# A change to a kernel

A Trainium2 kernel in raw Bass. Each change is traced through the code before it is run; then its result is given, and at the end why.

## The inputs

From the reference program:

~~~python
kernel_name = 'mk_gnn_resnorm_d4_gnn_r32_14f152'
~~~

The reference program's inputs, by name, type and shape:

~~~text
x: float32 [3125, 96]
src: int32 [103125]
dst: int32 [103125]
edge_attr_96: float32 [103125, 96]
L0_gnn_W_self: float32 [96, 96]
L0_gnn_W_neigh: float32 [96, 96]
L0_gnn_b: float32 [96]
L1_gnn_Wq: float32 [96, 96]
L1_gnn_bq: float32 [96]
L1_gnn_Wk: float32 [96, 96]
L1_gnn_bk: float32 [96]
L1_gnn_We: float32 [96, 96]
L1_gnn_be: float32 [96]
L1_gnn_Wv: float32 [96, 96]
L1_gnn_bv: float32 [96]
L2_gnn_weight: float32 [96, 96]
L2_gnn_bias: float32 [96]
L3_gnn_W_lin: float32 [96, 96]
L3_gnn_b_lin: float32 [96]
L3_gnn_W_root: float32 [96, 96]
L3_gnn_b_root: float32 [96]
~~~

## The kernel

This version passes the check below. Parts that the changes do not touch are left out, as marked.

~~~python
import concourse.bass as bass
from concourse import mybir
from contextlib import ExitStack
def residual_gnn_kernel(nc, x_in, src_in, dst_in, ea_in, w_self, w_neigh, w_kvq, w_edge, w_gcn, w_lin_root, out, n_nodes, n_edges):
    fp32, bf16, i32 = mybir.dt.float32, mybir.dt.bfloat16, mybir.dt.int32
    fp16, u8 = mybir.dt.float16, mybir.dt.uint8
    ALU, ACT, AX = mybir.AluOpType, mybir.ActivationFunctionType, mybir.AxisListType.X
    P = 128
    D = 96
    H = 8
    HD = D // H
    NB = x_in.shape[0] // P
    NR = NB * P
    NT = src_in.shape[1]
    G = 5
    CG = 6
    CT = G * CG
    C = NT // CT
    HT = CT // 2
    KV_RING = 3
    USED0 = KV_RING + 1
    QSCALE = float(HD) ** -0.5
    PAD_DST = 1 << 20
    LAST_BASE = NR - P
    PASSES_MAX = (n_nodes - 1) // P + 1
    NH = (n_nodes + P - 1) // P
# ... lines 27 to 32 stand in the diff
    with ctx:
        def sb(name, shape, dt=fp32):
            return ctx.enter_context(nc.sbuf_tensor(name, shape, dt))
        def pb(name, shape, dt=fp32):
            return ctx.enter_context(nc.psum_tensor(name, shape, dt))
        def sem(name):
            return ctx.enter_context(nc.semaphore(name))
        kv_tab = nc.dram_tensor("kv_tab", [NR, 2 * D], fp32, kind="Internal").ap()
        q_tab = nc.dram_tensor("q_tab", [NR, 3 * D], bf16, kind="Internal").ap()
        t2_tab = nc.dram_tensor("t2_tab", [NR, D], fp32, kind="Internal").ap()
        t3_tab = nc.dram_tensor("t3_tab", [NR, D], fp32, kind="Internal").ap()
        WA = D + 1
        WT = D + H
        sums = {0: nc.dram_tensor("sum0", [NR, WA], fp32, kind="Internal").ap(),
                1: nc.dram_tensor("sum1", [NR, WT], fp32, kind="Internal").ap(),
                2: nc.dram_tensor("sum2", [NR, WA], fp32, kind="Internal").ap(),
                3: nc.dram_tensor("sum3", [NR, WA], fp32, kind="Internal").ap()}
        tables = {0: x_in, 2: t2_tab, 3: t3_tab}
        def rows(ap):
            return ap.rearrange("(b p) d -> p b d", p=P)
        ident = sb("ident", [P, P])
# ... lines 54 to 58 left out
        ones = sb("ones", [P, P])
# ... lines 60 to 72 left out
        dst_all = sb("dst_all", [P, NT], i32)
        dst_f = sb("dst_f", [P, NT])
# ... lines 75 to 86 left out
        xa = sb("xa", [P, NB, D])
        ya = sb("ya", [P, NB, D])
        agg = sb("agg", [P, NB, WT])
        sq = agg[:, :, 0:D]
        stat = sb("stat", [P, 4, NB])
        outdeg = sb("outdeg", [P, NB])
        indeg = sb("indeg", [P, NB])
        dinv_out = sb("dinv_out", [P, NB])
        dinv_in = sb("dinv_in", [P, NB])
        parts = sb("parts", [P, NB, 3 * D + 2], bf16)
# ... lines 97 to 103 stand in the diff
            at += n
            return area[:, at - n:at]
        kv = carve(KV_RING * G * 2 * D).rearrange("p (r g d) -> p r g d", r=KV_RING, g=G)
        oh = carve(2 * G * P).rearrange("p (u g n) -> p u g n", u=2, g=G)
        ea = carve(KV_RING * G * P).rearrange("p (r n) -> p r n", r=KV_RING)
        prod = carve(2 * G * D).rearrange("p (u n) -> p u n", u=2)
        r3 = area[:, (KV_RING * 2 * D + 2 * P) * G:][:, 0:NB * D].rearrange("p (b d) -> p b d", d=D)
        block_b = area[:, 0:NH * P].bitcast(bf16).rearrange("p (u h n) -> p u h n", u=2, h=NH)
        BR = 4
# ... lines 113 to 115 left out
        w_self_t = sb("w_self_t", [D + 1, D])
        w_neigh_t = sb("w_neigh_t", [D, D])
        w_kvq_t = sb("w_kvq_t", [D + 1, 3 * D])
# ... lines 119 to 126 stand in the diff
        q_land = sb("q_land", [P, 3 * D], bf16)
        q_win = sb("q_win", [P, 3 * D], bf16)
# ... lines 129 to 135 stand in the diff
        Q_ps = [bank[2], bank[3]]
        T_ps = [bank[4][:, :].bitcast(bf16), bank[5][:, :].bitcast(bf16)]
# ... lines 138 to 143 stand in the diff
        s_ident = sem("ident_ready")
        s_identb = sem("identb_ready")
# ... lines 146 to 151 left out
        d_go, d_cv, d_ca, d_mm, d_ea, d_st, d_ev = (sem("dense_parts"), sem("dense_block_dve"), sem("dense_block_act"),
# ... lines 153 to 155 left out
        d_parts = sem("dense_dve_step")
# ... lines 157 to 159 left out
        class Agg:
            def __init__(self, k):
# ... lines 162 to 170 left out
                self.go = sem(n + "table_ready")
                self.step = sem(n + "dve_step")
        L = {k: Agg(k) for k in range(4)}
        A = L[1]
        A.q_ready, A.qwin = sem("L1_q_loaded"), sem("L1_q_window")
        A.ea_ready = [sem(f"L1_ea_ready{i}") for i in range(KV_RING)]
        A.e_done, A.ohT_ps, A.ohT_sb, A.q_done = sem("L1_e"), sem("L1_ohT_ps"), sem("L1_ohT_sb"), sem("L1_q")
        A.oh32, A.t1, A.t2, A.red, A.sc, A.exp, A.seg = (sem("L1_oh32"), sem("L1_t1"), sem("L1_t2"), sem("L1_red"),
# ... lines 179 to 186 stand in the diff
        sums_loaded = [sem(f"sums{k}_loaded") for k in range(4)]
        def passes(eng):
# ... lines 189 to 201 left out
        def _(sp):
# ... lines 203 to 209 left out
            for k in range(4):
                w = sums[k].shape[1]
                sp.dma_start(sums[k].rearrange("(p b) d -> p (b d)", p=P),
                             agg[:, :, :].rearrange("p b d -> p (b d)")[:, 0:NB * w]).then_inc(s_zeroed, 16)
            npass = passes(sp)
            def load_idx(a, it, c, h):
                sp.wait_ge(a.used, it * CG + h * (CG // 2) + 1)
                sp.dma_start(idx[:, h, :], src_in[:, bass.ds(c * CT + h * HT, HT)]).then_inc(a.idx_ready[h], 16)
            def aggregate(k):
                a = L[k]
                with sp.Fori(0, npass) as p:
                    with sp.Fori(0, C) as c:
                        it = sp.snap(p * C + c)
                        for h in range(2):
# ... lines 224 to 230 stand in the diff
                        it = sp.snap(p * C + c)
                        load_idx(a, it, c, 0)
                        b = sp.value_load(base_i[0:1, bass.ds(c + 1, 1)], min_val=0, max_val=LAST_BASE)
                        sp.wait_ge(a.qwin, it + 1)
                        sp.dma_start(q_land[:, :], q_tab[bass.ds(b, P), :]).then_inc(a.q_ready, 16)
                        for g in range(CG):
# ... lines 237 to 239 left out
                            sp.dma_start(ea[0:D, g % KV_RING, :],
                                         ea_in[:, bass.ds(c * (CT * P) + g * (G * P), G * P)]
                                         ).then_inc(a.ea_ready[g % KV_RING], 16)
            def load_sums(k, w):
                sp.wait_ge(sums_whole[k], 1)
                sp.dma_start(agg[:, :, 0:w], rows(sums[k])).then_inc(sums_loaded[k], 16)
            bad = load_bad(sp)
# ... lines 247 to 257 stand in the diff
                sp.wait_ge(s_t2, 1)
                sp.dma_start(rows(t2_tab), ya[:, :, :]).then_inc(s_tab2, 16)
                sp.wait_ge(s_tab2, 16)
                sp.sem_inc(L[2].go, 1)
                aggregate(2)
                load_sums(2, WA)
            with sp.If(bad):
                sp.wait_ge(s_t3, 1)
                sp.dma_start(rows(t3_tab), ya[:, :, :]).then_inc(s_tab3, 16)
                sp.wait_ge(s_tab3, 16)
                sp.sem_inc(L[3].go, 1)
                aggregate(3)
# ... lines 270 to 278 stand in the diff
            nc.gpsimd.iota(iota_i[:, :], [[1, P]], base=0, channel_multiplier=0).then_inc(s_pool, 1)
            nc.gpsimd.iota(key_i[:, :], [[1, KEYS]], base=0, channel_multiplier=0).then_inc(s_pool, 1)
            pool.wait_ge(s_pool, 1)
# ... lines 282 to 294 stand in the diff
                        it = pool.snap(p * C + c)
                        for g in range(CG):
# ... lines 297 to 323 left out
        def _(act):
# ... lines 325 to 339 left out
            def dense(m):
                def convert(b, u):
                    act.wait_ge(d_mm, b + (m * NH + 1))
# ... lines 343 to 351 stand in the diff
                        convert(i * 2 + (u + 1), 1 - u)
# ... lines 353 to 374 stand in the diff
                act.wait_ge(s_sqrt_in, roots[0])
                nc.scalar.activation(ap, ap, ACT.Sqrt).then_inc(s_sqrt, 1)
            dense(0)
            bad = load_bad(act)
# ... lines 379 to 387 stand in the diff
                    act.wait_ge(a.q_ready, (it + 1) * 16)
                    act.wait_ge(a.q_done, it * CG + 2)
                    nc.scalar.copy(q_win[:, :], q_land[:, :]).then_inc(a.qwin, 1)
                    for g in range(CG):
# ... lines 392 to 394 left out
                        nc.scalar.copy(ohT[:, u, :, :].rearrange("p g n -> p (g n)"), T_ps[u][:, 0:G * P]).then_inc(a.ohT_sb, 1)
# ... lines 396 to 403 left out
                    nc.scalar.copy(flush[:, 0:WT], acc[:, 0:WT]).then_inc(a.flush_ready, 1)
            root(dinv_out[:, :])
            root(stat[:, 2, :])
            with act.If(bad):
                act.nop()
            with act.Else():
# ... lines 410 to 416 stand in the diff
                dense(2)
            root(stat[:, 2, :])
        @block.tensor
        def _(pe):
            pe.wait_ge(s_ident, 1)
            pe.wait_ge(s_prep, 4)
            for m in range(2):
                last = nc.tensor.transpose(bank[m][0:C, 0:P], cmin[:, m * C:(m + 1) * C], ident[:, :])
            last.then_inc(s_prep_pe, 1)
            pe.wait_ge(s_prep, 8)
            for m in range(2):
                last = nc.tensor.transpose(bank[2 + m][:, 0:C], cwide[:, m, :], ident[0:C, 0:C])
# ... lines 429 to 443 left out
            with pe.Fori(0, BC // (2 * BR)) as i:
                for w in range(2 * BR):
                    window(i * (2 * BR) + w, w)
# ... lines 447 to 452 stand in the diff
                    pe.wait_ge(d_cv, n + 1)
                    pe.wait_ge(d_ev, n + 1)
                    for h in range(NH):
                        last = nc.tensor.matmul(N_o[u][:, 0:ONE + 1], block_b[:, u, h, :], parts[:, h, 0:ONE + 1],
                                                start=(h == 0), stop=(h == NH - 1))
                    last.then_inc(d_mm, 1)
                with pe.Fori(0, NH // 2) as i:
                    for u in range(2):
                        product(i * 2 + u, u)
                product(NH - 1, 0)
            def out_degrees():
# ... lines 464 to 466 left out
                with pe.Fori(0, NT // (2 * G)) as i:
                    for u in range(2):
                        pe.wait_ge(s_deg_oh, i * 2 + u + 2)
                        for j in range(G):
                            last = nc.tensor.matmul(bank[7][:, 0:NB], oh_b[:, u, j, :], oh_hi[:, u, j, :],
# ... lines 472 to 474 left out
            def aggregate(k):
                a = L[k]
                with pe.Fori(0, npass) as p:
                    with pe.Fori(0, C) as c:
                        it = pe.snap(p * C + c)
                        pe.wait_ge(a.flush_ready, p * (C + 1) + c + 1)
                        for g in range(CG):
                            r = g % KV_RING
                            pe.wait_ge(a.gathered[r], (it * 2 + g // KV_RING + 1) * (16 * G))
                            pe.wait_ge(a.oh_ready, it * CG + g + 1)
                            for j in range(G):
# ... lines 486 to 510 stand in the diff
            bad = load_bad(pe)
# ... lines 512 to 519 stand in the diff
                pe.wait_ge(a.used, n + USED0 + 1)
                pe.wait_ge(a.oh32, n + 3)
                for j in range(G):
                    last = nc.tensor.matmul(acc[:, 0:WT], oh[:, g % 2, j, :], msg[:, g % 2, j, :],
                                            start=(g == 0 and j == 0), stop=(g == CG - 1 and j == G - 1))
                last.then_inc(a.seg, 1)
            with pe.Fori(0, npass) as p:
                with pe.Fori(0, C) as c:
                    it = pe.snap(p * C + c)
                    for g in range(CG):
# ... lines 530 to 532 left out
                        for j in range(G):
                            last = nc.tensor.transpose(T_ps[u][:, j * P:(j + 1) * P], oh_b[:, u, j, :], ident_b[:, :])
# ... lines 535 to 545 left out
                        for j in range(G):
                            for part in range(3):
                                last = nc.tensor.matmul(Q_ps[u][:, j * D:(j + 1) * D], ohT[:, u, j, :],
                                                        q_win[:, part * D:(part + 1) * D],
                                                        start=(part == 0), stop=(part == 2))
                        last.then_inc(a.q_done, 1)
# ... lines 552 to 556 left out
            with pe.If(bad):
                out_degrees()
            with pe.If(bad):
# ... lines 560 to 567 stand in the diff
                dense(2)
        @block.vector
        def _(dve):
            class Steps:
                def __init__(self, s, base=0):
                    self.s, self.n, self.base = s, 0, base
                def __call__(self, ins):
                    self.n += 1
                    ins.then_inc(self.s, 1)
# ... lines 577 to 583 stand in the diff
            V.sem_inc(A.e_done, KV_RING)
            V.sem_inc(A.qwin, 1)
            V.sem_inc(b_wr, BR)
            V.sem_inc(b_mm, BR)
            for s_ in (d_mm, d_ev):
                V.sem_inc(s_, 2)
            for s_ in (A.oh32, A.ohT_ps, A.ohT_sb, A.q_done, A.t1, A.t2, A.seg):
                V.sem_inc(s_, 2)
            prep = Steps(s_prep)
# ... lines 593 to 617 left out
            prep(V.tensor_copy(iota_f[:, :], iota_i[:, :]))
            prep(V.tensor_copy(iota_h[:, :], key_i[:, :]))
            prep(V.memset(zero_b[:, :], 0.0))
# ... lines 621 to 627 stand in the diff
            prep(V.memset(first_i[:, :], 0))
            prep(V.tensor_copy(first_i[:, 0:BC], first_f[:, :]))
            prep(V.tensor_tensor(key[:, :].rearrange("p (c t) -> p c t", t=BT),
# ... lines 631 to 640 left out
            prep(V.tensor_scalar(dst_f[:, :], key[:, :], float(SW), float(PAD_DST), ALU.is_ge, ALU.mult))
            prep(V.tensor_tensor(dst_f[:, :], dst_f[:, :], key[:, :], ALU.add))
            prep(V.tensor_scalar(key[:, :], key[:, :], 0.0, float(PAD_DST), ALU.is_lt, ALU.mult))
# ... lines 644 to 649 stand in the diff
            def window_onehots(c, w):
# ... lines 651 to 654 left out
                for t in range(BT):
                    last = V.tensor_scalar(key_oh[:, w % BR, t, :], iota_h[:, :], key[:, bass.ds(c * BT + t, 1)], None,
                                           ALU.is_equal)
                last.then_inc(b_oh, 1)
# ... lines 659 to 669 left out
            def split(src, rest, st):
                st(V.tensor_copy(parts[:, :, HIGH:HIGH + D], src))
                st(V.tensor_tensor(rest, src, parts[:, :, HIGH:HIGH + D], ALU.subtract))
# ... lines 673 to 683 stand in the diff
                def evict(b, u):
                    n = b + m * NH
# ... lines 686 to 695 stand in the diff
                        evict(i * 2 + u, u)
                evict(NH - 1, 0)
                dve.wait_ge(d_ev, (m + 1) * NH + 2)
            def out_degrees():
# ... lines 700 to 702 left out
                V.sem_inc(s_deg_oh, 1)
                V.sem_inc(s_deg_mm, 2)
                with dve.Fori(0, NT // (2 * G)) as i:
                    for u in range(2):
                        dve.wait_ge(s_deg_mm, i * 2 + u + 1)
                        onehot(oh_b[:, u, :, :], P, lo_f, (i * 2 + u) * G)
                        onehot(oh_hi[:, u, :, :], NB, slot, (i * 2 + u) * G).then_inc(s_deg_oh, 1)
                dve.wait_ge(s_deg_mm, NT // G + 2)
                st(V.tensor_scalar(outdeg[:, :], bank[7][:, 0:NB], 1.0, None, ALU.max))
            npass = passes(dve)
            def start_pass_state(k):
                a = L[k]
                st = Steps(a.step)
                st(V.tensor_copy(slot[:, :], slot0[:, :]))
                st(V.tensor_copy(base_f[:, :], base0[0:1, :]))
# ... lines 718 to 731 stand in the diff
                dve.wait_ge(a.flushed, (p * (C + 1) + c + 1) * 16)
                V.tensor_copy(flush[:, 0:w], acc[:, 0:w]).then_inc(a.flush_ready, 1)
            def aggregate(k):
                a = L[k]
                pass_state = start_pass_state(k)
                pass_state(V.memset(kv[:, :, :, D:WA], 1.0))
                V.sem_inc(a.go, 1)
                with dve.Fori(0, npass) as p:
                    open_pass(k, p)
                    with dve.Fori(0, C) as c:
                        it = dve.snap(p * C + c)
                        for g in range(CG):
                            dve.wait_ge(a.used, it * CG + g + KV_RING)
                            onehot(oh[:, g % 2, :, :], P, slot, c * CT + g * G).then_inc(a.oh_ready, 1)
                        dve.wait_ge(a.used, (it + 1) * CG + USED0)
                        copy_window(a, p, c, it, WA)
                    close_pass(k, p)
            roots = [0]
            def root(ins):
# ... lines 751 to 784 stand in the diff
            V.tensor_copy(bad_i[:, :], bad_f[:, :]).then_inc(s_bad, 1)
            bad = load_bad(dve)
            with dve.If(bad):
                aggregate(0)
                dve.wait_ge(sums_loaded[0], 16)
            st(V.tensor_scalar(indeg[:, :], agg[:, :, D:WA].rearrange("p b o -> p (b o)"), 1.0, None, ALU.max))
            root(V.tensor_copy(dinv_in[:, :], indeg[:, :]))
# ... lines 792 to 812 stand in the diff
                dve.wait_ge(a.gathered[r], (it * 2 + g // KV_RING + 1) * (16 * G))
                pr = prod[:, u, :].rearrange("p (g d) -> p g d", g=G)
                V.tensor_tensor(pr, kv[:, r, :, 0:D], E_ps[u][:, 0:G * D].rearrange("p (g d) -> p g d", g=G),
                                ALU.mult).then_inc(a.t1, 1)
            def reduce_scores(it, g):
# ... lines 818 to 820 left out
                V.tensor_tensor(prod[:, u, :], prod[:, u, :], Q_ps[u][:, 0:G * D], ALU.mult).then_inc(a.t2, 1)
# ... lines 822 to 862 left out
            dve.wait_ge(sums_loaded[1], 16)
            with dve.If(bad):
                out_degrees()
            root(V.tensor_scalar(dinv_out[:, :], outdeg[:, :], 1.0, None, ALU.max))
# ... lines 867 to 900 stand in the diff
    import numpy as np
# ... lines 902 to 904 left out
    P, NR, NT, E, N = 128, 26 * 128, 810, 103125, 3125
# ... lines 906 to 936 left out
~~~

## The check

Each version is built for the chip and then run in the instruction-level simulator with its race detector on. The run must end, and the outputs must be finite and agree with the reference within bounds. A version can fail by a data race, a semaphore race, a deadlock, NaN or inf, wrong values, a read of memory that it has not written, or a refusal by the build. The simulator fills memory that was never written with NaN and refuses most reads of bytes that still belong to an earlier tile. The race detector takes semaphore waits and drains, with what follows from them, as order. Queue order serves between TensorE's matmuls and transposes, except in the row-tile case below; on another engine it does not order a compute instruction's write after an earlier compute instruction's read, whatever the distance. It also counts as data races, when nothing orders them, two engines on one PSUM bank and 32-partition quadrant, reads included; two matmuls from different row tiles of one tiling mode into one bank and quadrant; and two Pool instructions in which different Q7 cores both read or both write the same 16 partitions, the cores being counted from each operand's start partition. A wait on an engine's compute instruction covers its earlier compute instructions. Most reads of SBUF or PSUM bytes last written under another tensor's name are refused, padding included.

## Change 1, to the kernel above

~~~diff
--- before.py
+++ after.py
@@ -27,6 +27,7 @@
     SW = 16
     BT = 3
     BC = NT // BT
+    NP = NB // 2
     KEYS = NH * SW
     ACT_H = 15
     ctx = ExitStack()
@@ -97,7 +98,7 @@
         MID, LOW, HIGH, ONE = 0, D, 2 * D, 3 * D
         counts = sb("counts", [P, NH, NH * P], u8)
         area = sb("area", [P, NB * 3 * D])
-        kvq = area[:, :].rearrange("p (b d) -> p b d", d=3 * D)
+        kv_new = area[:, 0:NB * 2 * D].rearrange("p (b d) -> p b d", d=2 * D)
         at = 0
         def carve(n):
             nonlocal at
@@ -119,8 +120,9 @@
         w_edge_t = sb("w_edge_t", [D + 1, D])
         w_gcn_t = sb("w_gcn_t", [D + 1, D])
         w_lr_t = sb("w_lr_t", [D + 1, 2 * D])
-        xs = sb("xs", [P, 2, 2 * D])
-        xT = sb("xT", [D + 1, 2, 2 * P])
+        xs = sb("xs", [P, 2, 4, D])
+        xT = sb("xT", [D + 1, 2, 4 * P])
+        bn = sb("bn", [P, NB, 6])
         idx = sb("idx", [P, 2, HT], i32)
         oh_b = sb("oh_b", [P, 2, G, P], bf16)
         ohT = sb("ohT", [P, 2, G, P], bf16)
@@ -129,7 +131,7 @@
         sc = sb("sc", [P, 2, G * H])
         msg = sb("msg", [P, 2, G, WT])
         flush = sb("flush", [P, WT])
-        lo_f = sb("lo_f", [P, NT])
+        lo_f = dst_f
         oh_hi = sb("oh_hi", [P, 2, G, NB], bf16)
         bank = [pb(f"bank{i}", [P, 512]) for i in range(8)]
         E_ps = [bank[0], bank[1]]
@@ -138,6 +140,7 @@
         acc = bank[6]
         N_t = [bank[0], bank[1]]
         N_o = [bank[2], bank[3]]
+        N_2 = [bank[4], bank[5]]
         s_in_x, s_in_e, s_in_w, s_zeroed = sem("in_x"), sem("in_e"), sem("in_w"), sem("zeroed")
         s_zeros = sem("zeros_ready")
         s_pool = sem("pool_step")
@@ -179,8 +182,13 @@
                                                          sem("L1_scores"), sem("L1_exp"), sem("L1_segment"))
         n_go, n_staged, n_tr, n_xT = sem("node_input"), sem("node_staged"), sem("node_transposed"), sem("node_xT")
         n_mm, n_ev, n_step = sem("node_product"), sem("node_evicted"), sem("node_dve_step")
+        n_ea, n_bn, n_split = sem("node_evicted_act"), sem("node_statistics"), sem("node_split_step")
+        s_kv_stored, s_q_stored = sem("kv_rows_stored"), sem("q_rows_stored")
+        s_pool_split, d_free = sem("pool_split_step"), sem("dense_area_free")
+        d_tail, s_scaled = sem("dense_residual"), sem("edge_sums_scaled")
+        SPLIT = 5
         s_sqrt_in, s_sqrt = sem("sqrt_input"), sem("sqrt_done")
-        s_kvq, s_t2, s_t3, s_final = sem("kvq_ready"), sem("t2_ready"), sem("t3_ready"), sem("final_ready")
+        s_t2, s_t3, s_final = sem("t2_ready"), sem("t3_ready"), sem("final_ready")
         s_stored = sem("stored")
         s_waited = sem("waited")
         sums_whole = [sem(f"sums{k}_whole") for k in range(4)]
@@ -224,7 +232,7 @@
                             load_idx(a, it, c, h)
             def attention():
                 a = A
-                sp.wait_ge(a.go, 2)
+                sp.wait_ge(a.go, 1)
                 with sp.Fori(0, npass) as p:
                     wait_alone(sp, a.pass_ready, p + 1)
                     with sp.Fori(0, C) as c:
@@ -247,11 +255,13 @@
             with sp.If(bad):
                 aggregate(0)
                 load_sums(0, WA)
-            sp.wait_ge(s_kvq, 1)
-            sp.dma_start(rows(kv_tab), kvq[:, :, 0:2 * D]).then_inc(s_stored, 16)
-            sp.dma_start(rows(q_tab), parts[:, :, 0:3 * D]).then_inc(s_stored, 16)
-            sp.wait_ge(s_stored, 32)
-            sp.sem_inc(L[1].go, 1)
+            with sp.Fori(0, NP) as i:
+                sp.wait_ge(n_ea, i + 3)
+                sp.dma_start(rows(kv_tab)[:, bass.ds(i * 2, 2), :], kv_new[:, bass.ds(i * 2, 2), :]).then_inc(s_kv_stored, 16)
+                sp.wait_ge(n_split, i * SPLIT + SPLIT)
+                sp.dma_start(rows(q_tab)[:, bass.ds(i * 2, 2), :],
+                             parts[:, bass.ds(i * 2, 2), 0:3 * D]).then_inc(s_q_stored, 16)
+            sp.wait_ge(s_q_stored, 16 * NP)
             attention()
             load_sums(1, WT)
             with sp.If(bad):
@@ -270,9 +280,11 @@
                 load_sums(3, WA)
             sp.wait_ge(s_final, 1)
             full = n_nodes // P
-            sp.dma_start(out[0:full * P, :].rearrange("(b p) d -> p b d", p=P), xa[:, 0:full, :]).then_inc(s_stored, 16)
+            sp.dma_start(out[0:NP * P, :].rearrange("(b p) d -> p b d", p=P), xa[:, 0:NP, :]).then_inc(s_stored, 16)
+            sp.wait_ge(s_final, 2)
+            sp.dma_start(out[NP * P:full * P, :].rearrange("(b p) d -> p b d", p=P), xa[:, NP:full, :]).then_inc(s_stored, 16)
             sp.dma_start(out[full * P:n_nodes, :], xa[0:n_nodes - full * P, full, :]).then_inc(s_stored, 16)
-            sp.wait_ge(s_stored, 64)
+            sp.wait_ge(s_stored, 48)
         @block.gpsimd
         def _(pool):
             nc.gpsimd.memset(ident[:, :], 0.0).then_inc(s_pool, 1)
@@ -282,13 +294,26 @@
             nc.gpsimd.affine_select(out=ident[:, :], in_=ident[:, :], compare_op=ALU.not_equal, fill=1.0, base=0,
                                     pattern=[[-1, P]], channel_multiplier=1).then_inc(s_ident, 1)
             nc.gpsimd.memset(counts[:, :, :].rearrange("p h n -> p (h n)").bitcast(i32), 0).then_inc(b_clear, 1)
+            pool.wait_ge(s_in_x, 16)
+            for n, (to, ins) in enumerate(((HIGH, xa), (None, xa), (MID, ya), (None, ya), (LOW, ya))):
+                if n:
+                    pool.wait_ge(s_pool_split, n)
+                if to is None:
+                    last = HIGH if n == 1 else MID
+                    nc.gpsimd.tensor_tensor(ya[:, :, :], ins[:, :, :], parts[:, :, last:last + D],
+                                            ALU.subtract).then_inc(s_pool_split, 1)
+                else:
+                    nc.gpsimd.tensor_copy(parts[:, :, to:to + D], ins[:, :, :]).then_inc(s_pool_split, 1)
             npass = passes(pool)
             def add_window(a, k, w, b, n):
                 pool.wait_ge(a.flush_ready, n + 1)
                 pool.dma_start(sums[k][bass.ds(b, P), :], flush[:, 0:w], accum_op=ALU.add).then_inc(a.flushed, 16)
             def run(k, table, w_row, w_sum):
                 a = L[k]
-                pool.wait_ge(a.go, 2 if k else 1)
+                if k == 1:
+                    pool.wait_ge(s_kv_stored, 16 * NP)
+                else:
+                    pool.wait_ge(a.go, 2 if k else 1)
                 with pool.Fori(0, npass) as p:
                     wait_alone(pool, a.pass_ready, p + 1)
                     with pool.Fori(0, C) as c:
@@ -343,9 +368,14 @@
                     nc.scalar.copy(block_b[:, u, 0:ACT_H, :], counts[:, 0:ACT_H, bass.ds(b * P, P)]).then_inc(d_ca, 1)
                 def evict(b, u):
                     act.wait_ge(d_mm, b + (m * NH + 3))
-                    nc.scalar.copy(agg[:, bass.ds(b, 1), 0:WA].rearrange("p o d -> p (o d)"),
-                                   N_o[u][:, HIGH:HIGH + WA]).then_inc(d_ea, 1)
-                act.wait_ge(d_go, m + 1)
+                    if m == 0:
+                        nc.scalar.copy(agg[:, bass.ds(b, 1), 0:WA].rearrange("p o d -> p (o d)"),
+                                       N_o[u][:, HIGH:HIGH + WA]).then_inc(d_ea, 1)
+                    else:
+                        nc.scalar.activation(agg[:, bass.ds(b, 1), 0:D].rearrange("p o d -> p (o d)"),
+                                             N_o[u][:, HIGH:HIGH + D], ACT.Copy,
+                                             scale=dinv_in[:, bass.ds(b, 1)]).then_inc(d_ea, 1)
+                act.wait_ge(d_free, m + 1)
                 convert(0, 0)
                 with act.Fori(0, NH // 2) as i:
                     for u in range(2):
@@ -353,22 +383,37 @@
                         evict(i * 2 + u, u)
                 evict(NH - 1, 0)
             npass = passes(act)
-            def node(m, ins):
+            def node(m, ins, out2=None):
+                def stage(i, u):
+                    act.wait_ge(n_tr, i + (m * NP + 1))
+                    for k, src in enumerate(ins):
+                        last = nc.scalar.copy(xs[:, u, 2 * k:2 * k + 2, :], src[:, bass.ds(i * 2, 2), 0:D])
+                    last.then_inc(n_staged, 1)
+                def copy_transposes(i, u):
+                    act.wait_ge(n_tr, i + (m * NP + 3))
+                    act.wait_ge(n_mm, i + (m * NP + 1))
+                    w = 2 * len(ins) * P
+                    nc.scalar.copy(xT[0:D, u, 0:w], N_t[u][0:D, 0:w]).then_inc(n_xT, 1)
+                def evict(i, u):
+                    if out2 is not None:
+                        act.wait_ge(n_mm, i + (m * NP + 3))
+                        w = out2.shape[2]
+                        nc.scalar.copy(out2[:, bass.ds(i * 2, 2), :],
+                                       N_2[u][:, 0:2 * w].rearrange("p (q d) -> p q d", q=2)).then_inc(n_ea, 1)
                 act.wait_ge(n_go, m + 1)
-                with act.Fori(0, NB // 2) as i:
+                stage(0, 0)
+                stage(1, 1)
+                copy_transposes(0, 0)
+                with act.Fori(0, NP // 2 - 1) as i:
                     for u in range(2):
-                        n = i * 2 + (u + m * NB)
-                        act.wait_ge(n_tr, n + 1)
-                        for k, src in enumerate(ins):
-                            last = nc.scalar.copy(xs[:, u, k * D:(k + 1) * D],
-                                                  src[:, bass.ds(i * 2 + u, 1), 0:D].rearrange("p o d -> p (o d)"))
-                        last.then_inc(n_staged, 1)
-                    for u in range(2):
-                        n = i * 2 + (u + m * NB)
-                        act.wait_ge(n_tr, n + 3)
-                        act.wait_ge(n_mm, n + 1)
-                        w = len(ins) * P
-                        nc.scalar.copy(xT[0:D, u, 0:w], N_t[u][0:D, 0:w]).then_inc(n_xT, 1)
+                        stage(i * 2 + (u + 2), u)
+                        copy_transposes(i * 2 + (u + 1), 1 - u)
+                        evict(i * 2 + u, u)
+                stage(NP - 1, 0)
+                for n in (NP - 3, NP - 2):
+                    copy_transposes(n + 1, (n + 1) % 2)
+                    evict(n, n % 2)
+                evict(NP - 1, 0)
             roots = [0]
             def root(ap):
                 roots[0] += 1
@@ -379,9 +424,12 @@
             root(dinv_in[:, :])
             node(0, [xa, agg])
             root(stat[:, 2, :])
-            node(1, [xa])
+            node(1, [xa], kv_new)
             a = A
             nc.scalar.preload_act_table(ACT.Exp)
+            act.wait_ge(s_kv_stored, 16 * NP)
+            nc.scalar.copy(ea[D:D + 1, :, :].rearrange("p r n -> p (r n)"),
+                           ones[D:D + 1, 0:1].broadcast_to([1, KV_RING * G * P])).then_inc(a.go, 1)
             with act.Fori(0, npass) as p:
                 with act.Fori(0, C) as c:
                     it = act.snap(p * C + c)
@@ -410,7 +458,7 @@
                 dense(1)
             node(2, [agg])
             root(stat[:, 2, :])
-            node(3, [xa])
+            node(3, [xa], r3)
             with act.If(bad):
                 act.nop()
             with act.Else():
@@ -447,6 +495,11 @@
             for w in range(BC % (2 * BR)):
                 window(BC // (2 * BR) * (2 * BR) + w, w)
             def dense(m):
+                if m:
+                    pe.wait_ge(d_go, m)
+                else:
+                    pe.wait_ge(s_pool_split, 5)
+                    pe.wait_ge(d_go, 1)
                 def product(b, u):
                     n = b + m * NH
                     pe.wait_ge(d_ca, n + 1)
@@ -486,25 +539,34 @@
                                 last = nc.tensor.matmul(acc[:, 0:WA], oh[:, g % 2, j, :], kv[:, r, j, 0:WA],
                                                         start=(g == 0 and j == 0), stop=(g == CG - 1 and j == G - 1))
                             last.then_inc(a.used, 1)
-            def node(m, widths, n_out):
+            def node(m, products):
+                ins = 1 + max(k for terms in products for k, _, _ in terms)
+                def transposes(i, u):
+                    pe.wait_ge(n_staged, i + (m * NP + 1))
+                    pe.wait_ge(n_xT, i + (m * NP + 1))
+                    for k in range(2 * ins):
+                        last = nc.tensor.transpose(N_t[u][0:D, k * P:(k + 1) * P], xs[:, u, k, :], ident[:, :])
+                    last.then_inc(n_tr, 1)
+                def product(i, u):
+                    pe.wait_ge(n_xT, i + (m * NP + 3))
+                    pe.wait_ge(n_ev, i + (m * NP + 1))
+                    if len(products) == 2:
+                        pe.wait_ge(n_ea, i + (m // 2 * NP + 1))
+                    for terms, o in zip(products, (N_o, N_2)):
+                        for q in range(2):
+                            for j, (k, w, w_rows) in enumerate(terms):
+                                n = w.shape[1]
+                                last = nc.tensor.matmul(o[u][:, q * n:(q + 1) * n],
+                                                        xT[0:w_rows, u, (2 * k + q) * P:(2 * k + q + 1) * P], w,
+                                                        start=(j == 0), stop=(j == len(terms) - 1))
+                    last.then_inc(n_mm, 1)
                 pe.wait_ge(n_go, m + 1)
-                with pe.Fori(0, NB // 2) as i:
+                transposes(0, 0)
+                with pe.Fori(0, NP // 2) as i:
                     for u in range(2):
-                        n = i * 2 + (u + m * NB)
-                        pe.wait_ge(n_staged, n + 1)
-                        pe.wait_ge(n_xT, n + 1)
-                        for k in range(len(widths)):
-                            last = nc.tensor.transpose(N_t[u][0:D, k * P:(k + 1) * P], xs[:, u, k * D:(k + 1) * D],
-                                                       ident[:, :])
-                        last.then_inc(n_tr, 1)
-                    for u in range(2):
-                        n = i * 2 + (u + m * NB)
-                        pe.wait_ge(n_xT, n + 3)
-                        pe.wait_ge(n_ev, n + 1)
-                        for k, (w, w_rows) in enumerate(widths):
-                            last = nc.tensor.matmul(N_o[u][:, 0:n_out], xT[0:w_rows, u, k * P:(k + 1) * P], w[:, :],
-                                                    start=(k == 0), stop=(k == len(widths) - 1))
-                        last.then_inc(n_mm, 1)
+                        transposes(i * 2 + (u + 1), 1 - u)
+                        product(i * 2 + u, u)
+                product(NP - 1, 0)
             dense(0)
             pe.wait_ge(s_degsum, 1)
             nc.tensor.matmul(bank[4][0:1, 0:1], degsum[:, :], ones[:, 0:1], start=True, stop=True).then_inc(s_total, 1)
@@ -512,8 +574,8 @@
             with pe.If(bad):
                 aggregate(0)
             pe.wait_ge(s_in_w, 96)
-            node(0, [(w_self_t, D + 1), (w_neigh_t, D)], D)
-            node(1, [(w_kvq_t, D + 1)], 3 * D)
+            node(0, [[(0, w_self_t[:, :], D + 1), (1, w_neigh_t[:, :], D)]])
+            node(1, [[(0, w_kvq_t[:, 2 * D:3 * D], D + 1)], [(0, w_kvq_t[:, 0:2 * D], D + 1)]])
             a = A
             def segment(it, g):
                 n = it * CG + g
@@ -560,8 +622,8 @@
                 aggregate(2)
             with pe.Else():
                 dense(1)
-            node(2, [(w_gcn_t, D + 1)], D)
-            node(3, [(w_lr_t, D + 1)], 2 * D)
+            node(2, [[(0, w_gcn_t[:, :], D + 1)]])
+            node(3, [[(0, w_lr_t[:, 0:D], D + 1)], [(0, w_lr_t[:, D:2 * D], D + 1)]])
             with pe.If(bad):
                 aggregate(3)
             with pe.Else():
@@ -577,7 +639,7 @@
                     dve.wait_ge(self.s, self.base + self.n)
             V = nc.vector
             V.memset(agg[:, :, :], 0.0).then_inc(s_zeros, 1)
-            for s_ in (n_tr, n_xT, n_mm, n_ev):
+            for s_ in (n_tr, n_xT, n_mm, n_ev, n_ea):
                 V.sem_inc(s_, 2)
             for k in range(4):
                 V.sem_inc(L[k].used, USED0)
@@ -621,7 +683,6 @@
             prep(V.memset(xT[D:D + 1, :, :], 1.0))
             prep(V.tensor_scalar(dst_all[:, :], src_all[:, :], P - 1, None, ALU.bitwise_and))
             prep(V.tensor_scalar(src_all[:, :], src_all[:, :], 7, None, ALU.logical_shift_right))
-            prep(V.tensor_copy(lo_f[:, :], dst_all[:, :]))
             prep(V.tensor_copy(lo_h[:, :], dst_all[:, :]))
             prep(V.tensor_copy(iota_6[:, :, :], iota_f[:, :].unsqueeze(2).broadcast_to([P, P, 2 * BT])))
             dve.wait_ge(s_prep_pe, 3)
@@ -644,6 +705,7 @@
             prep(V.tensor_tensor(dst_f[:, :], dst_f[:, :], key[:, :], ALU.add))
             prep(V.scalar_tensor_tensor(out=key[:, :], in0=src_all[:, :], scalar=float(SW), in1=dst_f[:, :],
                                         op0=ALU.mult, op1=ALU.add))
+            prep(V.tensor_copy(lo_f[:, :], dst_all[:, :]))
             def onehot(dst, width, vals, at):
                 return V.tensor_tensor(dst, iota_f[:, 0:width].unsqueeze(1).broadcast_to([P, G, width]),
                                        vals[:, bass.ds(at, G)].unsqueeze(2).broadcast_to([P, G, width]), ALU.is_equal)
@@ -673,11 +735,7 @@
                 st(V.tensor_copy(parts[:, :, MID:MID + D], rest))
                 st(V.tensor_tensor(rest, rest, parts[:, :, MID:MID + D], ALU.subtract))
                 st(V.tensor_copy(parts[:, :, LOW:LOW + D], rest))
-            def dense(m, src, st):
-                split(src, agg[:, :, 0:D], st)
-                st(V.memset(agg[:, NH:NB, :], 0.0))
-                st(V.memset(parts[:, :, ONE:ONE + 1], 1.0))
-                V.sem_inc(d_go, 1)
+            def dense(m, src=None, tail=None):
                 def convert(b, u):
                     dve.wait_ge(d_mm, b + (m * NH + 1))
                     V.tensor_copy(block_b[:, u, ACT_H:NH, :], counts[:, ACT_H:NH, bass.ds(b * P, P)]).then_inc(d_cv, 1)
@@ -686,10 +744,21 @@
                     row = agg[:, bass.ds(b, 1), 0:D].rearrange("p o d -> p (o d)")
                     dve.wait_ge(d_mm, n + 3)
                     dve.wait_ge(d_ea, n + 1)
-                    V.tensor_tensor(row, row, N_o[u][:, MID:MID + D], ALU.add).then_inc(d_st, 1)
+                    scale = dinv_in[:, bass.ds(b, 1)] if m else 1.0
+                    V.scalar_tensor_tensor(out=row, in0=N_o[u][:, MID:MID + D], scalar=scale, in1=row,
+                                           op0=ALU.mult, op1=ALU.add).then_inc(d_st, 1)
                     dve.wait_ge(d_st, n + 1)
-                    V.tensor_tensor(row, row, N_o[u][:, LOW:LOW + D], ALU.add).then_inc(d_ev, 1)
+                    V.scalar_tensor_tensor(out=row, in0=N_o[u][:, LOW:LOW + D], scalar=scale, in1=row,
+                                           op0=ALU.mult, op1=ALU.add).then_inc(d_ev, 1)
+                    if tail:
+                        tail(b, n)
+                V.sem_inc(d_free, 1)
                 convert(0, 0)
+                if src is not None:
+                    st = Steps(d_parts)
+                    split(src, agg[:, :, 0:D], st)
+                    st(V.memset(agg[:, NH:NB, :], 0.0))
+                V.sem_inc(d_go, 1)
                 with dve.Fori(0, NH // 2) as i:
                     for u in range(2):
                         convert(i * 2 + (u + 1), 1 - u)
@@ -718,14 +787,14 @@
                 return st
             def open_pass(k, p):
                 a = L[k]
-                st = Steps(a.step, p * 4 + 3)
+                st = Steps(a.step, p * 4 + (2 if k == 1 else 3))
                 st(V.tensor_scalar(base_i[0:1, 1:C + 1], base_f[:, :], float(LAST_BASE), None, ALU.min))
                 st(V.memset(flush[:, :], 0.0))
                 V.sem_inc(a.pass_ready, 1)
                 V.sem_inc(a.flush_ready, 1)
             def close_pass(k, p):
                 dve.wait_ge(L[k].flushed, (p + 1) * (16 * (C + 1)))
-                st = Steps(L[k].step, p * 4 + 5)
+                st = Steps(L[k].step, p * 4 + (4 if k == 1 else 5))
                 st(V.tensor_scalar(slot[:, :], slot[:, :], float(-P), None, ALU.add))
                 st(V.tensor_scalar(base_f[:, :], base_f[:, :], float(P), None, ALU.add))
             def copy_window(a, p, c, n, w):
@@ -751,34 +820,85 @@
                 roots[0] += 1
                 ins.then_inc(s_sqrt_in, 1)
                 dve.wait_ge(s_sqrt, roots[0])
-            def layer_norm(y, dst):
-                wide = stat[:, 0, :].unsqueeze(2).broadcast_to([P, NB, D])
-                st(V.tensor_reduce(stat[:, 0, :], y, AX, ALU.add))
-                st(V.tensor_scalar(stat[:, 0, :], stat[:, 0, :], 1.0 / D, None, ALU.mult))
-                st(V.tensor_tensor(y, y, wide, ALU.subtract))
-                st(V.tensor_tensor(sq, y, y, ALU.mult))
-                st(V.tensor_reduce(stat[:, 1, :], sq, AX, ALU.add))
-                root(V.tensor_scalar(stat[:, 2, :], stat[:, 1, :], 1.0 / D, 1e-5, ALU.mult, ALU.add))
+            def layer_norm(y, dst, dst_ready=None):
+                even, odd = bn[:, :, 1], bn[:, :, 4]
+                st(V.tensor_tensor(stat[:, 1, :], even, odd, ALU.subtract))
+                st(V.tensor_tensor(stat[:, 1, :], stat[:, 1, :], stat[:, 1, :], ALU.mult))
+                st(V.scalar_tensor_tensor(out=stat[:, 1, :], in0=stat[:, 1, :], scalar=D / 4, in1=bn[:, :, 2],
+                                          op0=ALU.mult, op1=ALU.add))
+                st(V.tensor_tensor(stat[:, 1, :], stat[:, 1, :], bn[:, :, 5], ALU.add))
+                roots[0] += 1
+                V.tensor_scalar(stat[:, 2, :], stat[:, 1, :], 1.0 / D, 1e-5, ALU.mult, ALU.add).then_inc(s_sqrt_in, 1)
+                st(V.tensor_tensor(stat[:, 0, :], even, odd, ALU.add))
+                st(V.tensor_scalar(stat[:, 0, :], stat[:, 0, :], 0.5, None, ALU.mult))
+                st(V.tensor_tensor(y, y, stat[:, 0, :].unsqueeze(2).broadcast_to([P, NB, D]), ALU.subtract))
+                dve.wait_ge(s_sqrt, roots[0])
                 st(V.reciprocal(stat[:, 3, :], stat[:, 2, :]))
-                st(V.tensor_tensor(dst, y, stat[:, 3, :].unsqueeze(2).broadcast_to([P, NB, D]), ALU.mult))
-            def node(m, n_out, evict):
-                with dve.Fori(0, NB // 2) as i:
+                for half in (slice(0, NP), slice(NP, NB)):
+                    ins = V.tensor_tensor(dst[:, half, :], y[:, half, :],
+                                          stat[:, 3, half].unsqueeze(2).broadcast_to([P, NP, D]), ALU.mult)
+                    if dst_ready is not None:
+                        ins.then_inc(dst_ready, 1)
+                if dst_ready is None:
+                    st.n += 1
+                    ins.then_inc(st.s, 1)
+                    dve.wait_ge(st.s, st.n)
+            def statistics(y):
+                for b in range(NB):
+                    last = V.bn_stats(bn[:, b, :], y[:, b, :])
+                st(last)
+            def node(m, evict):
+                with dve.Fori(0, NP // 2) as i:
                     for u in range(2):
-                        dve.wait_ge(n_mm, i * 2 + (u + m * NB + 3))
-                        evict(i * 2 + u, N_o[u]).then_inc(n_ev, 1)
-                dve.wait_ge(n_ev, (m + 1) * NB + 2)
+                        dve.wait_ge(n_mm, i * 2 + (u + m * NP + 3))
+                        evict(i * 2 + u, N_o[u])
+                dve.wait_ge(n_mm, NP - 1 + m * NP + 3)
+                evict(NP - 1, N_o[0])
+            def pair(ps):
+                return ps[:, 0:2 * D].rearrange("p (q d) -> p q d", q=2)
+            def residual(m):
+                def evict(i, ps):
+                    V.tensor_tensor(ya[:, bass.ds(i * 2, 2), :], xa[:, bass.ds(i * 2, 2), :], pair(ps),
+                                    ALU.add).then_inc(n_ev, 1)
+                    dve.wait_ge(n_ev, i + (m * NP + 3))
+                    for q in range(2):
+                        last = V.bn_stats(bn[:, bass.ds(i * 2 + q, 1), :].rearrange("p o n -> p (o n)"),
+                                          blk(ya, i * 2 + q))
+                    last.then_inc(n_bn, 1)
+                node(m, evict)
+                dve.wait_ge(n_bn, (m // 2 + 1) * NP)
+            def split_pairs(m, take):
+                def evict(i, ps):
+                    two = bass.ds(i * 2, 2)
+                    whole, rest = ya[:, two, :], agg[:, two, 0:D]
+                    n = i * SPLIT + m // 2 * NP * SPLIT
+                    take(whole, ps, two).then_inc(n_ev, 1)
+                    dve.wait_ge(n_ev, i + (m * NP + 3))
+                    V.tensor_copy(parts[:, two, HIGH:HIGH + D], whole).then_inc(n_split, 1)
+                    dve.wait_ge(n_split, n + 1)
+                    V.tensor_tensor(rest, whole, parts[:, two, HIGH:HIGH + D], ALU.subtract).then_inc(n_split, 1)
+                    dve.wait_ge(n_split, n + 2)
+                    V.tensor_copy(parts[:, two, MID:MID + D], rest).then_inc(n_split, 1)
+                    dve.wait_ge(n_split, n + 3)
+                    V.tensor_tensor(rest, rest, parts[:, two, MID:MID + D], ALU.subtract).then_inc(n_split, 1)
+                    dve.wait_ge(n_split, n + 4)
+                    V.tensor_copy(parts[:, two, LOW:LOW + D], rest).then_inc(n_split, 1)
+                node(m, evict)
+                dve.wait_ge(n_split, (m // 2 + 1) * NP * SPLIT)
             st = Steps(n_step)
             def blk(t, b, w=D):
                 return t[:, bass.ds(b, 1), 0:w].rearrange("p o d -> p (o d)")
-            def dense_or_edges(k, m):
-                with dve.If(bad):
-                    aggregate(k)
-                    dve.wait_ge(sums_loaded[k], 16)
-                with dve.Else():
-                    dense(m, ya[:, :, :], Steps(d_parts, 7 * (m - 1)))
-            dve.wait_ge(s_in_x, 16)
+            def wide(t):
+                return t.unsqueeze(2).broadcast_to([P, NB, D])
+            def scaled_edge_sums(k):
+                aggregate(k)
+                dve.wait_ge(sums_loaded[k], 16)
+                V.tensor_tensor(agg[:, :, 0:D], agg[:, :, 0:D], wide(dinv_in[:, :]), ALU.mult).then_inc(s_scaled, 1)
+                dve.wait_ge(s_scaled, k - 1)
             dve.wait_ge(s_zeroed, 64)
-            dense(0, xa[:, :, :], st)
+            st(V.memset(agg[:, NH:NB, :], 0.0))
+            st(V.memset(parts[:, :, ONE:ONE + 1], 1.0))
+            dense(0)
             V.reduce_sum(degsum[:, :], agg[:, :, D:WA].rearrange("p b o -> p (b o)"), AX).then_inc(s_degsum, 1)
             dve.wait_ge(s_total, 1)
             st(V.tensor_scalar(bad_f[:, :], bank[4][0:1, 0:1], float(n_edges), None, ALU.not_equal))
@@ -792,21 +912,15 @@
             st(V.reciprocal(dinv_in[:, :], dinv_in[:, :]))
             st(V.reciprocal(stat[:, 0, :], indeg[:, :]))
             dve.wait_ge(s_in_x, 16)
-            V.tensor_tensor(agg[:, :, 0:D], agg[:, :, 0:D], stat[:, 0, :].unsqueeze(2).broadcast_to([P, NB, D]),
-                            ALU.mult).then_inc(n_go, 1)
-            node(0, D, lambda b, ps: V.tensor_tensor(blk(ya, b), blk(xa, b), ps[:, 0:D], ALU.add))
+            dve.wait_ge(s_pool_split, 5)
+            V.tensor_tensor(agg[:, :, 0:D], agg[:, :, 0:D], wide(stat[:, 0, :]), ALU.mult).then_inc(n_go, 1)
+            residual(0)
             layer_norm(ya[:, :, :], xa[:, :, :])
             V.sem_inc(n_go, 1)
-            node(1, 3 * D, lambda b, ps: V.tensor_copy(blk(kvq, b, 3 * D), ps[:, 0:3 * D]))
-            q = kvq[:, :, 2 * D:3 * D]
-            st(V.tensor_scalar(q, q, QSCALE, None, ALU.mult))
-            split(q, q, st)
-            V.sem_inc(s_kvq, 1)
+            split_pairs(1, lambda whole, ps, two: V.tensor_scalar(whole, pair(ps), QSCALE, None, ALU.mult))
             a = A
-            pass_state = start_pass_state(1)
-            dve.wait_ge(s_stored, 32)
-            pass_state(V.memset(ea[D:D + 1, :, :], 1.0))
-            V.sem_inc(a.go, 1)
+            start_pass_state(1)
+            dve.wait_ge(s_kv_stored, 16 * NP)
             def scores(it, g):
                 u, r, n = g % 2, g % KV_RING, it * CG + g
                 dve.wait_ge(a.e_done, n + KV_RING + 1)
@@ -867,34 +981,46 @@
             st(V.reciprocal(dinv_out[:, :], dinv_out[:, :]))
             st(V.tensor_scalar(agg[:, :, D:WT], agg[:, :, D:WT], 1e-6, None, ALU.add))
             st(V.reciprocal(agg[:, :, D:WT], agg[:, :, D:WT]))
-            for h in range(H):
-                st(V.tensor_tensor(agg[:, :, h * HD:(h + 1) * HD], agg[:, :, h * HD:(h + 1) * HD],
-                                   agg[:, :, D + h:D + h + 1].broadcast_to([P, NB, HD]), ALU.mult))
+            for half in (slice(0, NP), slice(NP, NB)):
+                sums4 = agg[:, half, 0:D].rearrange("p b (h d) -> p b h d", h=H)
+                st(V.tensor_tensor(sums4, sums4, agg[:, half, D:WT].unsqueeze(3).broadcast_to([P, NP, H, HD]), ALU.mult))
             st(V.tensor_tensor(ya[:, :, :], agg[:, :, 0:D], xa[:, :, :], ALU.add))
+            statistics(ya)
             layer_norm(ya[:, :, :], xa[:, :, :])
-            V.tensor_tensor(ya[:, :, :], xa[:, :, :], dinv_out[:, :].unsqueeze(2).broadcast_to([P, NB, D]),
-                            ALU.mult).then_inc(s_t2, 1)
+            V.tensor_tensor(ya[:, :, :], xa[:, :, :], wide(dinv_out[:, :]), ALU.mult).then_inc(s_t2, 1)
             dve.wait_ge(s_t2, 1)
-            dense_or_edges(2, 1)
-            V.tensor_tensor(agg[:, :, 0:D], agg[:, :, 0:D], dinv_in[:, :].unsqueeze(2).broadcast_to([P, NB, D]),
-                            ALU.mult).then_inc(n_go, 1)
-            node(2, D, lambda b, ps: V.tensor_tensor(blk(ya, b), blk(xa, b), ps[:, 0:D], ALU.add))
+            with dve.If(bad):
+                scaled_edge_sums(2)
+            with dve.Else():
+                dense(1, ya[:, :, :])
+            V.sem_inc(n_go, 1)
+            residual(2)
             layer_norm(ya[:, :, :], xa[:, :, :])
             V.sem_inc(n_go, 1)
-            def evict3(b, ps):
-                V.tensor_copy(blk(r3, b), ps[:, D:2 * D])
-                return V.tensor_copy(blk(ya, b), ps[:, 0:D])
-            node(3, 2 * D, evict3)
-            V.tensor_tensor(ya[:, :, :], ya[:, :, :], dinv_in[:, :].unsqueeze(2).broadcast_to([P, NB, D]),
-                            ALU.mult).then_inc(s_t3, 1)
-            dve.wait_ge(s_t3, 1)
-            dense_or_edges(3, 2)
-            st(V.tensor_tensor(ya[:, :, :], agg[:, :, 0:D], dinv_in[:, :].unsqueeze(2).broadcast_to([P, NB, D]), ALU.mult))
-            st(V.tensor_tensor(ya[:, :, :], ya[:, :, :], r3, ALU.add))
-            st(V.tensor_scalar(ya[:, :, :], ya[:, :, :], 0.0, None, ALU.max))
-            st(V.tensor_tensor(ya[:, :, :], ya[:, :, :], xa[:, :, :], ALU.add))
-            layer_norm(ya[:, :, :], xa[:, :, :])
-            V.sem_inc(s_final, 1)
+            split_pairs(3, lambda whole, ps, two: V.tensor_tensor(
+                whole, pair(ps), dinv_in[:, two].unsqueeze(2).broadcast_to([P, 2, D]), ALU.mult))
+            st(V.memset(agg[:, NH:NB, :], 0.0))
+            dve.wait_ge(n_ea, 2 * NP + 2)
+            V.sem_inc(s_t3, 1)
+            def residual3(b, n, dense_row=True):
+                t = (n - 2 * NH) * 3
+                row = blk(ya, b)
+                if dense_row:
+                    dve.wait_ge(d_ev, n + 3)
+                V.tensor_tensor(row, blk(agg, b), blk(r3, b), ALU.add).then_inc(d_tail, 1)
+                dve.wait_ge(d_tail, t + 1)
+                V.scalar_tensor_tensor(out=row, in0=row, scalar=0.0, in1=blk(xa, b), op0=ALU.max,
+                                       op1=ALU.add).then_inc(d_tail, 1)
+                dve.wait_ge(d_tail, t + 2)
+                V.bn_stats(bn[:, bass.ds(b, 1), :].rearrange("p o n -> p (o n)"), row).then_inc(d_tail, 1)
+            with dve.If(bad):
+                scaled_edge_sums(3)
+                for b in range(NH):
+                    residual3(b, 2 * NH + b, dense_row=False)
+            with dve.Else():
+                dense(2, tail=residual3)
+            dve.wait_ge(d_tail, 3 * NH)
+            layer_norm(ya[:, :, :], xa[:, :, :], s_final)
 def kernel(x, src, dst, edge_attr_96, L0_gnn_W_self, L0_gnn_W_neigh, L0_gnn_b, L1_gnn_Wq, L1_gnn_bq, L1_gnn_Wk, L1_gnn_bk,
            L1_gnn_We, L1_gnn_be, L1_gnn_Wv, L1_gnn_bv, L2_gnn_weight, L2_gnn_bias, L3_gnn_W_lin, L3_gnn_b_lin,
            L3_gnn_W_root, L3_gnn_b_root):
~~~

### Trace

1. The hunks, in order.
   - `NP = NB // 2` = 13 (NB = 26, NH = 25).
   - `kvq` becomes `kv_new` over area[0:4992].
   - `xs` and `xT` grow, `bn` is new, `lo_f = dst_f`, and `N_2` is banks 4 and 5.
   - New semaphores: `n_ea`, `n_bn`, `n_split`, `s_kv_stored`, `s_q_stored`, `s_pool_split`, `d_free`, `d_tail`, `s_scaled`.
   - SP stores kv and q in 13 pairs, and the final store in two parts.
   - Pool splits xa into `parts` for dense 0.
   - ACT: `dense` waits `d_free`; evict scales; `node` is pipelined over pairs; ACT writes row D of `ea`.
   - PE: `dense` gains waits on `d_go`; `node` works on pairs.
   - DVE: `lo_f` copy moved, `dense` reordered, pass-state bases, `layer_norm` from bn_stats, `residual`, `split_pairs`, `residual3`.

2. Space: xs adds 1536 bytes per partition, xT 2048, bn 26·6·4 = 624, and `lo_f` gives back 810·4 = 3240. The net growth is 968 bytes, which is small.

3. Does `lo_f = dst_f` destroy a value still needed? The copy now follows the `key` instruction that reads `dst_f` as in1, and `prep` waits after each step. Later printed one-hots read `lo_f`. The removed earlier `prep` shifts step numbers; the printed waits 4 and 8 are on PE, and PE's third wait on `s_prep` is left out, so nothing is concluded there.

4. Pool split. Steps n = 0..4 wait `s_pool_split` n: HIGH from xa, ya = xa − HIGH, MID from ya, ya −= MID, LOW from ya. All operands are SBUF and start at partition 0, so each core keeps its own partitions. PE dense 0 waits `s_pool_split` 5 and `d_go` 1; the ONE column is memset with a wait before `d_go`. DVE's later write of ya is behind `dve.wait_ge(s_pool_split, 5)`. Closed.

5. Node pairs.
   - `n_ea` and `n_ev` start at 2. In node 1, product(0) waits n_ev ≥ 14 and holds 2+13 = 15; product(2) waits n_ev 16, met by evict 0, which shares its slot u = 0. n_ea for product(2) is 3, met by ACT evict 0.
   - Product(12) waits n_ea 13, which is evict 10.
   - In node 3 the offset `m // 2 * NP` is 13, matching the node 1 increments.
   - ACT trips: stage(0), stage(1), six pairs staging 2..13?
   The loop is `Fori(0, NP // 2 - 1)`, five trips, staging 2..11; then stage(12), copies 11 and 12, evicts 10, 11, 12. This covers 0..12.

6. Stores and attention. SP waits n_ea i+3 (evict i gives i+3) and n_split 5i+5, five increments per pair. `kv_new` overlaps kv, oh and the start of ea, so Pool, ACT and DVE each wait `s_kv_stored` 208 before overwriting. SP's `a.go` 1 comes from ACT's copy into `ea[D:D+1]`, partition 96 on both sides. Pass-state steps for k = 1: base 2 after two steps, open uses 3 and 4, close starts from 4. The counts agree.

7. Layer norm. bn_stats gives even and odd means and sums of squares; the combined sum is M2e + M2o + 24·diff², and D/4 = 24. The mean is half the sum of means. The halves are [0:13] and [13:26]. `s_final` 1 and 2 gate the two stores, and three DMAs on `s_stored` make 48. Consistent.

8. Dense 0 on DVE: `d_free` 1, convert(0,0), then `d_go` 1. ACT evict writes agg after d_mm, which follows PE's wait on `d_go`, behind s_zeroed. DVE reads one PSUM operand per instruction, after `d_ea`. Ordered.

9. Dense 1. The old ACT waited `act.wait_ge(d_go, m + 1)` = 2 before its first convert, so PE's `d_ca` wait implied a finished split. Now ACT waits `d_free` 2, which DVE raises before the split: `V.sem_inc(d_free, 1)`, `convert(0, 0)`, then `split(src, agg[:, :, 0:D], st)`, the agg memset, then `V.sem_inc(d_go, 1)`. The guard left is PE's `if m: pe.wait_ge(d_go, m)`, which for m = 1 asks d_go ≥ 1.

10. Does anything make that value mean the second split? The printed increments of `d_go` are one per DVE dense call: dense(0) makes it 1, dense(1) makes it 2. So PE's wait at m = 1 is already met by dense 0. In product(0,0), n = 25: `d_ca` 26 comes from ACT after `d_free` 2; `d_cv` 26 comes from DVE's convert(0,0), issued before the split; `d_ev` 26 is met, since 2+25 = 27. None follows the split's writes.

11. So PE's matmul reads `parts[:, h, 0:ONE + 1]` while DVE's `tensor_copy(parts[:, :, HIGH:HIGH + D], src)` and the MID and LOW copies are still to come. The Trainium skill's overview states that engines are unsynchronized except through semaphores, so nothing orders these accesses. ACT's first evict into agg, gated by d_mm, can also collide with DVE's `rest` in agg. The branch is taken when the edge total equals n_edges, the ordinary case; it is the Else of `bad`.

12. Dense 2 asks d_go 2, also already met, but there the parts were written in split_pairs(3), whose n_split wait precedes convert(0,0), so `d_cv` covers them. `r3` at area 4160..6656 lies beyond block_b's 3200. `residual3` counts three `d_tail` steps per row, 75 in all. These close.

13. Ranking: the missing order between DVE's split and PE's matmuls in dense 1 holds on every schedule, as no semaphore separates them. Stale parts would also give wrong values, but the race is met first. The forecast is a data race on `parts` (and `agg`).

Verdict before the run: it fails with a data race (chance of passing: 4 in 100).

### Result

The version failed with a data race.

~~~text
RaceCondition: Single-core race (core 0)
READ(parts) without proper synchronization with prior op WRITE(parts) which is DVE instruction #2388, but this READ is only synchronized with DVE instructions through #2387.
Prior Instruction I-4659 : DVE TensorCopy out=[dt.bfloat16@parts_set+192:[[7540, 128], [290, 26], [1, 96]]] in=[dt.float32@ya_set:[[2496, 128], [1, 2496]]]  update:S[dense_dve_step]++1
Current Instruction I-2936 :  PE Matmult wait:S[dense_evicted]>=R[PE_tmp_2931] out=[dt.float32@bank2_set:[[512, 128], [1, 289]]] in=[dt.bfloat16@parts_set:[[7540, 128], [1, 289]], dt.bfloat16@area_set:[[14976, 128], [1, 128]]] start_tensor_calc=True stop_tensor_calc=False tile_size=(128, 128) tile_position=(0, 0) 
~~~

## Trying a fix

Steps 9 to 11 found it: DVE #2388, the TensorCopy at `parts` offset 192, is the HIGH copy of dense 1's split. PE's matmul, one partition row of 289 columns, is ordered only through #2387, because `pe.wait_ge(d_go, m)` accepts dense 0's increment.

~~~diff
--- before.py
+++ after.py
@@ -497,5 +497,5 @@
             def dense(m):
                 if m:
-                    pe.wait_ge(d_go, m)
+                    pe.wait_ge(d_go, m + 1)
                 else:
                     pe.wait_ge(s_pool_split, 5)
~~~

Dense 1 now asks for 2, raised after every split step and the agg memset have been waited for; ACT's evictions follow through `d_mm`. Dense 2 asks for 3, which DVE raises after a `convert(0, 0)` that needs no new product, so no cycle forms. Space is unchanged. The main risk is a later fault in nodes 2 and 3 or the residual tail that this race hid. Chance of passing: 88 in 100.

The patched version passed the check.

The pass confirms that waiting for this phase's `d_go` removes the race and uncovers no second fault; the patched version was not run on a chip. It cures the fault and keeps `convert(0, 0)` ahead of the split. In dense 2 it adds only the order after that convert, which `d_cv` already required. Calling the split before `d_free` and the convert would also serve, but loses that overlap. "one partition row of 289 columns": the read spans 128 partitions, 289 elements in each.

## Why change 1 failed

A wait for at least a count that an earlier phase has already reached does not order the waiter after the work of the present phase. The rule follows from how such a wait works: it asks for a value, not for a particular increment. Before change 1, ACT's `act.wait_ge(d_go, m + 1)` protected the read, since PE's wait on `d_ca` followed it.

A chip could give wrong values too: the Trainium skill's big-picture page has the engines run in parallel and synchronize only through semaphores, so PE could multiply old or half-written parts (not run).

The trace in hindsight. The forecast of the trace was right, and steps 9 to 11 decided it.

Step 3 left the count of PE's third wait on `s_prep` open because that wait is not printed; the patched version's pass settles it for the simulator.

The second collision in step 11, ACT's first evict into `agg` against the split's `rest`, was not reported. The patched version lacks it: the evict waits `d_mm`, which then follows `d_go` 2. The wait of dense 2 on `d_go` in step 12, already met, was harmless, since `n_split` is waited before the convert.

To carry over. When a cumulative semaphore is reused across phases and a producer's work is moved after an earlier handshake, check that the waited value can be reached only by this phase's increment, or that another wait orders the work before its use, and list what the old wait on the other engine had covered.
